# A change to a kernel

A Trainium2 kernel in raw Bass. Each change is traced through the code before it is run; then its result is given, and at the end why.

## The inputs

The reference program's inputs, by name, type and shape:

~~~text
L0_attn_x: float32 [8, 256, 256]
L0_attn_Wq: float32 [256, 2048]
L0_attn_Wk: float32 [256, 512]
L0_attn_Wv: float32 [256, 512]
L0_attn_Wo: float32 [2048, 256]
L0_attn_gq: float32 [128]
L0_attn_gk: float32 [128]
L0_ffn_gate_w: float32 [8, 256]
L0_ffn_w1: float32 [8, 176, 256]
L0_ffn_w2: float32 [8, 256, 176]
L0_ffn_w3: float32 [8, 176, 256]
L0_ffn_sw1: float32 [176, 256]
L0_ffn_sw2: float32 [256, 176]
L0_ffn_sw3: float32 [176, 256]
L0_ffn_expert_bias: float32 [8]
L0_c: float32 [8, 256]
L0_wmod: float32 [256, 1536]
L1_attn_w_q: float32 [128, 256]
L1_attn_w_k: float32 [128, 256]
L1_attn_w_v: float32 [128, 256]
L1_attn_w_o: float32 [256, 128]
L1_attn_gate: float32 [1]
L1_attn_M: float32 [128, 128]
L1_attn_z: float32 [128]
L1_ffn_norm_w: float32 [256]
L1_ffn_gate_w: float32 [16, 256]
L1_ffn_gate_b: float32 [16]
L1_ffn_w1: float32 [16, 512, 256]
L1_ffn_b1: float32 [16, 512]
L1_ffn_w2: float32 [16, 256, 256]
L1_ffn_b2: float32 [16, 256]
L1_c: float32 [8, 256]
L1_wmod: float32 [256, 1536]
~~~

## The kernel

This version passes the check below. Parts that the changes do not touch are left out, as marked.

~~~python
import numpy as np
import concourse.bass as bass
from concourse import mybir
from contextlib import ExitStack
ALU = mybir.AluOpType
ACT = mybir.ActivationFunctionType
AXX = mybir.AxisListType.X
F32 = mybir.dt.float32
BF16 = mybir.dt.bfloat16
U32 = mybir.dt.uint32
I32 = mybir.dt.int32
NB, NT, NU = 8, 16, 128
EXPERTS, TOPK = (8, 16), (2, 4)
# ... lines 14 to 19 stand in the diff
    for name, stages in {
        "kv_on_pe": "k_mm v_mm k_t", "kv_on_dve": "k_var k_n k_out", "kv_on_act": "k_sq v_out",
        "rsqrt_on_pool": "ln_rs k_rs q_rs f_rs", "norm_on_dve": "ln_var ln_x",
        "mod_on_pe": "mod_mm modc_mm", "mod_on_dve": "silu mod_out mod_clamp mod_one modc_out",
        "route_on_pe": "f_t f_gate f_rank s_mm s_t", "route_on_act": "f_sq f_src f_ht f_hb f_gb f_sig f_exp s_tanh s_at",
        "route_on_dve": "f_var f_top f_hot f_gw f_sum f_macc f_w f_pos s_act s_x",
        "dense_on_pe": "d_mm d_t d_y", "dense_on_act": "d_tanh d_at", "dense_on_dve": "d_act",
        "gain_on_pool": "f_gain f_x",
        "set_on_act": "silu_t gate_t", "set_on_dve": "b1_one gate zrow ones_v", "set_on_pool": "zeros zrow_0",
        "count_on_pe": "n_mm n_pre n_sel", "count_on_dve": "n_blk n_tab n_bi",
        "block_on_pe": "x_t h_mm y_mm", "block_on_act": "w_in x_out e_tanh", "block_on_dve": "e_a e_b e_g e_act y_out",
        "b2_on_pe": "g_t g_mm", "b2_on_dve": "g_add",
        "lin_on_pe": "qk_mm vv_mm ls_mm num o1_t wo1", "lin_on_dve": "el_min el_out ls_mask den o1", "lin_on_act": "el_exp vv_out o1_out",
        "res_on_dve": "res",
    }.items()
    for stage in stages.split()
}
# ... lines 37 to 45 stand in the diff
        "POOL": "y_add 1.6 zeros .3 w0_in 1.6 zrow_0 .5 ln_rs .75 k_rs 1.05 q_rs 1.05 f_rs .75 q_sq 1.08 f_mul 1.3 f_add 1.3 f_gain 1.1 f_x 1.15 f_send 1.2",
        "SP": "clear 2.0 w12 2.0 xb 1.2 w2x 1.2 store .1 bc .1 mod_store .1 acc_zero 2.8 zrow_store 2.0",
    }.items()
    for stage, weight in zip(stages.split()[::2], stages.split()[1::2])
}
HOP, LANDING = 0.2, {"bc": 5.0, "mod_store": 4.0, "clear": 14.0, "w12": 22.0, "xb": 3.2, "w2x": 3.5, "y_add": 4.0, "f_send": 3.0, "store": 4.0}
LANDED = {"x0": 4.5, "cT": 4.0, "wmA": 6.0, "wk": 10.0, "wv": 11.5, "wq": 17.0, "wo": 24.0, "x": 30.0, "wmB": 45.0, "wm1": 50.0, "sw": 55.0, "small1": 55.0, "tables": 20.0, "w0": 60.0}
# ... lines 53 to 55 left out
    def wait_ge(self, sem, value):
        if self.passed.get(sem.name, 0) < value:
            self.passed[sem.name] = value
            self.eng.wait_ge(sem, value)
# ... lines 60 to 65 left out
class Plan:
# ... lines 67 to 71 left out
    def add(self, stage, *key, slot=0, by=1, bank=None, first=False, last=False):
        k = (stage, *key)
        sem = SIGNAL.get(stage, stage), slot
# ... lines 75 to 139 left out
def do(stage, *key, **how):
    return {"do": (stage, *key), **how}
def lay_out():
# ... lines 143 to 150 left out
        bk = yield do("h_t", l, b, first=True, after=([("modc_out", 0)] + [("q_mm", 8 * b - 9)] * (b >= 2) if l == 0 else [("modc_out", 1)] + [("vv_mm", b - 1)] * (b > 0)))
        yield do("h_mod", l, b, bank=bk, last=True)
    def keys(b, t):
        bk = yield do("k_mm", b, t, first=True, after=[("h_mod", 0, b), ("in", "wk")])
# ... lines 155 to 158 left out
        bk = yield do("k_t", b, t, first=True, after=[("scores", 16 * (b - 1) - 1)] * (b >= 2))
        yield do("k_out", b, t, bank=bk, last=True)
    def values(b, t):
        bk = yield do("v_mm", b, t, first=True, after=[("h_mod", 0, b), ("in", "wv")] + [("pv", 16 * (b - 1) - 1)] * (b >= 2))
# ... lines 163 to 172 left out
        bk = yield do("modc_mm", 0, first=True, after=[("in", "wmA")])
# ... lines 174 to 222 left out
    def unit(u):
# ... lines 224 to 233 left out
        yield do("pv", u, bank=3 + u % 2, after=[("v_out", b, 0), ("v_out", b, 1)])
        yield do("o_out", u, bank=3 + u % 2, last=True, after=[("wo", u - 2)] * (u >= 2))
        yield do("wo", u, bank=5, first=(h == 0), after=[("in", "wo")] + [("wo", u - 1)] * (u > 0))
        if h == 0 and b + 1 < NB:
            p.chain(KV, att_kv(b + 1))
        if h == 15:
            yield do("res", 0, b, bank=5, last=True, after=[("bc", 0, b)])
            p.chain(EARLY, ffn0(b))
    def ffn0(b):
# ... lines 243 to 250 stand in the diff
        for i in range(2):
            p.chain(EARLY, shared(b, i))
        bk = yield do("f_gate", 0, b, first=True)
        yield do("f_sig", b, bank=bk, last=True)
        yield do("f_top", 0, b)
        yield do("f_hot", 0, b)
        yield do("f_gw", b, after=[("d_act", b - 1, 1, 7)] * prev)
# ... lines 258 to 262 left out
    def shared(b, i):
        bk = yield do("s_mm", b, i, first=True, after=[("f_ht", 0, b), ("in", "sw")] + [("s_x", b - 1, i)] * (b > 0))
        yield do("s_tanh", b, i, bank=bk)
        yield do("s_act", b, i, bank=bk, last=True)
        bk = yield do("s_t", b, i, first=True)
        yield do("s_at", b, i, bank=bk, last=True)
        bk = yield do("d_y", b, i, first=True, after=[("d_at", b, i, 0), ("d_at", b, i, 1)])
        yield do("s_x", b, i, bank=bk, last=True)
        if i == 1:
            if b + 3 < NB:
                yield do("bc", 0, b + 3, slot=b % 3, by=16, after=[("s_x", b, 0)], aside=True)
            p.chain(LATE, lin_attn(b))
# ... lines 275 to 287 stand in the diff
        f0 = yield do("qk_mm", b, first=True, aside=True)
        f1 = yield do("vv_mm", b, first=True)
        yield do("el_min", b, bank=f0, after=[("qk_mm", b)])
        yield do("el_exp", b, aside=True)
        yield do("vv_out", b, bank=f1, last=True, after=[("vv_mm", b)])
# ... lines 293 to 304 left out
        f0 = yield do("wo1", b, first=True, after=[("bc", 1, b)])
        yield do("res", 1, b, bank=f0, last=True)
        p.chain(LATE, ffn1(b))
    def ffn1(b):
# ... lines 309 to 316 stand in the diff
        yield do("f_src", b, after=[("f_send", 1, b - 1, 1, 3), ("f_t", 1, b - 1), ("g_t", b - 1)] * prev)
        yield do("f_gb", b, aside=True)
        bk = yield do("f_t", 1, b, first=True)
        yield do("f_ht", 1, b, bank=bk, last=True)
        bk = yield do("f_gate", 1, b, first=True)
        yield do("f_top", 1, b, bank=bk, last=True)
        yield do("f_exp", b, aside=True)
        yield do("f_hot", 1, b, after=[("f_rank", 1, b - 1)] * prev)
        yield do("f_sum", 1, b, after=[("f_exp", b)])
        bk = yield do("f_rank", 1, b, first=True, after=[("f_macc", 1, b - 1)] * prev, aside=True)
        yield do("f_macc", 1, b)
        if b in (PART - 1, NB - 1):
            p.chain(LATE, spread(b // (NB - 1)))
        yield do("f_w", 1, b)
        p.chain(LATE, offsets(b))
        yield do("f_pos", 1, b, bank=bk, last=True, after=[("f_rank", 1, b)])
        for i in range(2):
            for k in range(4):
                yield do("f_send", 1, b, i, k, slot=b % 4, by=16, aside=True, after=[("f_gb", b), ("clear", 2 * b + 1)])
    def offsets(b):
        bk = yield do("g_t", b, first=True)
        yield do("g_out", b, bank=bk, last=True, after=[("g_mm", b - 1)] * (b > 0))
        bk = yield do("g_mm", b, first=True)
# ... lines 340 to 346 left out
        bk = yield do("n_mm", part, first=True, after=[("s_x", PART - 1, 1)] + [("f_t", 1, NB - 1), ("f_gate", 1, NB - 1)] * part)
# ... lines 348 to 355 left out
        after = [("n_bi", 0), ("res", 0, NB - 1), ("store", PART - 1), ("f_send", 1, PART - 1, 1, 3)] + [("y_out", n - RINGS[0])] * (n >= RINGS[0])
# ... lines 357 to 422 left out
def build(nc, I, out):
    with ExitStack() as ctx:
# ... lines 425 to 428 left out
        LOADS = ("x0", "x1", "x2", "x3", "x4", "cT", "wmA", "wmB", "wm1", "ident", "wk", "wv", "wq", "wo", "gqk", "tables", "cb16", "sw", "small1", "bias", "w0")
        L = {k: ctx.enter_context(nc.semaphore(f"in_{k}")) for k in LOADS}
# ... lines 431 to 433 left out
        def done(stage, *key):
            slot, n = plan.value[(stage, *key)]
            return sems[slot], n
        def mine(stage, *key):
            return sems[plan.value[(stage, *key)][0]]
# ... lines 439 to 442 left out
        RA = sb("RA", [128, 16384])
        RB = sb("RB", [128, 12608])
        X = sb("X", [128, NT, 256])
        BC = sb("BC", [128, 6, 1024])
# ... lines 447 to 453 stand in the diff
        wo1 = RC[:, 6848:7104]
        def ra(a, n):
            return RA[:, a:a + n]
        def sc(a, n):
            return SC[:, a:a + n]
# ... lines 459 to 485 left out
        XB = (X[:, 0:12, :].rearrange("p t n -> p (t n)")[:, 0:530 * RINGS[0]].rearrange("p (r n) -> p r n", r=RINGS[0]),
              RC[:, 0:530 * RINGS[1]].rearrange("p (r n) -> p r n", r=RINGS[1]))
        F0, LA, F1 = 0, 5108, 7798
        hhT2 = tuple(sc(a, 512).rearrange("p (t c n) -> p t c n", t=2, c=2) for a in (F0, F1))
        xn2 = tuple(pair(sc(a + 512, 512)) for a in (F0, F1))
        hh2 = tuple(pair(sc(a + 1024, 512)) for a in (F0, F1))
        xsc = sc(F1 + 1536, 1058)
        sact = sc(F0 + 1536, 704).rearrange("p (r n) -> p r n", r=2)
# ... lines 494 to 501 stand in the diff
        V1, A1 = pair(sc(LA + 1536, 258)), sc(LA + 1794, 384)
        o1b, O1T = pair(e1[:, 0:256]), e1[:, 256:512]
        mrow, mtmp = SC[0:8, LA:LA + 1536], SC[0:8, F1 + 1024:F1 + 1536]
        zz = sc(F1, 256)
        ident = sb("ident", [128, 128])
        cb16 = sb("cb16", [128, 128 * 4], BF16)
        identb, triadd, ustrict, ones_b = (cb16[:, 128 * i:128 * i + 128] for i in range(4))
# ... lines 509 to 537 left out
        gh = sb("gh", [128, 2, 2, 8])
# ... lines 539 to 546 left out
        to = sb("to", [128, 3], U32)
# ... lines 548 to 570 left out
        def psum(stage, *key):
            return bank[plan.at[(stage, *key)]]
# ... lines 573 to 576 left out
        def modulate(eng, on, l, b):
# ... lines 578 to 580 left out
            if b:
                on.wait_ge(*(done("f_t", 0, b - 1) if l == 0 else done("f_x", b - 1)))
            eng.tensor_tensor(v["hh"], v["xn"], row(l, b, 512), ALU.mult).then_inc(mine("f_mul", l, b), 1)
        def shift(eng, on, l, b):
            v = route(l)
            on.wait_ge(*done("f_mul", l, b))
            eng.tensor_tensor(v["hh"], v["hh"], row(l, b, 256), ALU.add).then_inc(mine("f_add", l, b), 1)
# ... lines 588 to 595 left out
        def _(sp):
            on = Once(sp)
            sp.dma_start(cT[:, :, :, :].rearrange("p l c n -> p (l c n)"), I["cT"]).then_inc(L["cT"], 16)
            sp.dma_start(wmod[0][:, :, 0:512], wm[0][:, :, 0:512]).then_inc(L["wmA"], 16)
            sp.dma_start(Wk, I["L0_attn_Wk"].rearrange("(c p) n -> p c n", c=2)).then_inc(L["wk"], 16)
            sp.dma_start(Wv, I["L0_attn_Wv"].rearrange("(c p) n -> p c n", c=2)).then_inc(L["wv"], 16)
            sp.dma_start(Wq, I["L0_attn_Wq"].rearrange("(c p) n -> p c n", c=2)).then_inc(L["wq"], 16)
            sp.dma_start(X[:, 2:4, :], x_v[:, 2:4, :]).then_inc(L["x1"], 16)
            sp.dma_start(Wo, I["L0_attn_Wo"].rearrange("(h p) n -> p h n", p=128)).then_inc(L["wo"], 16)
# ... lines 605 to 610 left out
            sp.dma_start(wqkv, I["wqkv"].rearrange("(c p) n -> p c n", c=2)).then_inc(L["small1"], 16)
            sp.dma_start(wo1, I["wo1"]).then_inc(L["small1"], 16)
            sp.dma_start(sw13[:, :, :], I["sw13"].rearrange("(c p) n -> p c n", c=2)).then_inc(L["sw"], 16)
            sp.dma_start(sw2[:, :, :], I["sw2"].rearrange("(c p) n -> p c n", c=2)).then_inc(L["sw"], 16)
            sp.dma_start(gw0[:, :, :].rearrange("p c n -> p (c n)"), I["gw0"]).then_inc(L["sw"], 16)
            sp.dma_start(gw1[:, :, :].rearrange("p c n -> p (c n)"), I["gw1"]).then_inc(L["small1"], 16)
            sp.dma_start(gb1[:, :], I["L1_ffn_gate_b"].rearrange("(a n) -> a n", a=1).broadcast_to([128, 16])).then_inc(L["small1"], 16)
            sp.dma_start(nw[:, :], I["nw"]).then_inc(L["small1"], 16)
            sp.dma_start(b1[:, :, :].rearrange("p j e -> p (j e)"), I["b1"]).then_inc(L["bias"], 16)
            sp.dma_start(b2[:, :], I["L1_ffn_b2"]).then_inc(L["bias"], 16)
            sp.dma_start(Mz[:, 0:128], I["L1_attn_M"]).then_inc(L["small1"], 16)
            sp.dma_start(Mz[:, 128:129], I["L1_attn_z"].rearrange("(p a) -> p a", a=1)).then_inc(L["small1"], 16)
            sp.dma_start(gat[:, 0:1], I["L1_attn_gate"].rearrange("(a n) -> a n", a=1).broadcast_to([128, 1])).then_inc(L["small1"], 16)
# ... lines 624 to 626 left out
            def bc(l, b):
                on.wait_ge(*done("mod_store", l))
                if l == 0 and b < 3:
                    on.wait_ge(*done("mod_mm", 0, 2))
                elif l == 0 and b >= 3:
                    on.wait_ge(*done("s_x", b - 3, 1))
                    on.wait_ge(*done("f_add", 0, b - 3))
                elif l == 1 and b >= 2:
                    on.wait_ge(*done("f_gain", b - 2))
                    on.wait_ge(*done("f_gb", b - 2))
                    on.wait_ge(*done("f_add", 1, b - 2))
                else:
                    on.wait_ge(*done("modc_mm", 1))
# ... lines 640 to 650 left out
            def xb(n):
                if n < FIRST:
# ... lines 653 to 656 left out
                    on.wait_ge(*done("res", 0, NB - 1))
# ... lines 658 to 660 left out
                else:
# ... lines 662 to 666 left out
                    on.wait_ge(*done("wo1", NB - 1))
# ... lines 668 to 671 left out
            def w2x(n):
                on.wait_ge(*done("n_bi", n >= FIRST))
                on.wait_ge(*done("res", 0, NB - 1))
                on.wait_ge(*done("wo", NU - 1))
                if n >= 4:
                    on.wait_ge(*done("y_mm", n - 4))
                r = sp.value_load(table(0, n), min_val=0, max_val=15)
                sp.dma_start(W2[:, n % 4, :, :].rearrange("p c n -> p (c n)"), I["w2b"][bass.ds(r, 1), :, :].rearrange("a p n -> p (a n)")).then_inc(mine("w2x", n), 16)
            def w12():
                on.wait_ge(*done("wo", NU - 1))
                on.wait_ge(*done("res", 0, NB - 1))
                for q in range(4):
                    sp.dma_start(W1[:, 4 * q:4 * q + 4, :, :].rearrange("p e c n -> p (e c n)"), I["w1"][:, 4096 * q:4096 * q + 4096]).then_inc(mine("w12"), 16)
            def store(b):
                on.wait_ge(*done("f_x", b))
# ... lines 687 to 692 left out
            on.wait_ge(*done("store", NB - 1))
            on.wait_ge(*done("merge"))
        @block.tensor
        def _(pe):
# ... lines 697 to 701 left out
            def h_t(l, b):
# ... lines 703 to 709 left out
                m.then_inc(mine("h_t", l, b), 1)
            def k_mm(b, t):
                ps = psum("k_mm", b, t)
                on.wait_ge(*done("h_mod", 0, b))
# ... lines 714 to 717 left out
                m.then_inc(mine("k_mm", b, t), 1)
            def v_mm(b, t):
                ps = psum("v_mm", b, t)
                on.wait_ge(*done("h_mod", 0, b))
# ... lines 722 to 725 left out
                m.then_inc(mine("v_mm", b, t), 1)
            def k_t(b, t):
# ... lines 728 to 732 left out
                m.then_inc(mine("k_t", b, t), 1)
            def mod_mm(l, n):
# ... lines 735 to 741 left out
                m.then_inc(mine("mod_mm", l, n), 1)
            def modc_mm(l):
# ... lines 744 to 749 left out
                m.then_inc(mine("modc_mm", l), 1)
            def f_t(l, b):
                v = route(l)
                on.wait_ge(*done("f_add" if l == 0 else "f_src", *((l, b) if l == 0 else (b,))))
# ... lines 754 to 757 left out
                m.then_inc(mine("f_t", l, b), 1)
            def f_gate(l, b):
                v, E = route(l), EXPERTS[l]
                gw = (gw0, gw1)[l]
                on.wait_ge(*done("f_ht", l, b))
# ... lines 763 to 767 left out
                m.then_inc(mine("f_gate", l, b), 1)
            def f_rank(l, b):
# ... lines 770 to 781 left out
                m.then_inc(mine("f_rank", l, b), 1)
            def s_mm(b, i):
                v = route(0)
                on.wait_ge(*done("f_ht", 0, b))
                clear("s_mm", b, i)
                for c in range(2):
                    m = pe.matmul(psum("s_mm", b, i)[:, 0:352], v["hhT"][:, i, c, :], sw13[:, c, :], start=(c == 0), stop=(c == 1))
                m.then_inc(mine("s_mm", b, i), 1)
            def s_t(b, i):
                on.wait_ge(*done("s_act", b, i))
                clear("s_t", b, i)
                for c in range(2):
                    m = pe.transpose(psum("s_t", b, i)[0:88, c * 128:c * 128 + 128], sact[:, i, c * 88:c * 88 + 88], ident[:, :])
                m.then_inc(mine("s_t", b, i), 1)
            def d_mm(b, i, e):
                ps = psum("d_mm", b, i, e)
                on.wait_ge(*done("f_hb", 0, b))
                on.wait_ge(L["w0"], 32)
                clear("d_mm", b, i, e)
                for c in range(2):
                    m = pe.matmul(ps[:, 0:352], hhB[:, i, c, :], w13[:, c, e, :], start=(c == 0), stop=(c == 1))
# ... lines 803 to 815 stand in the diff
                on.wait_ge(*done("s_at", b, i))
                on.wait_ge(*done("d_at", b, i, 0))
                on.wait_ge(*done("d_at", b, i, 1))
# ... lines 819 to 828 stand in the diff
                clear("p_t", u)
                for n in range(3):
                    m = pe.transpose(psum("p_t", u)[:, n * 128:n * 128 + 128], P[:, u % 4, n * 128:n * 128 + 128], ident[:, :])
                m.then_inc(mine("p_t", u), 1)
            def scores(u):
# ... lines 834 to 843 left out
                pe.matmul(diagonal, identb, triadd.unsqueeze(1).broadcast_to([128, 2, 128]), start=False, stop=True, skip_group_check=True).then_inc(mine("scores", u), 1)
            def q_mm(p):
                b, h = p // 8, 2 * (p % 8)
                on.wait_ge(*done("h_mod", 0, b))
# ... lines 848 to 860 left out
            def pv(u):
# ... lines 862 to 864 left out
                on.wait_ge(*done("v_out", b, 0))
                on.wait_ge(*done("v_out", b, 1))
# ... lines 867 to 877 left out
            def n_mm(part):
                ps, Mt = psum("n_mm", part), Macc[:, (PART, NB)[part], :]
                on.wait_ge(*done("f_macc", 1, (PART, NB)[part] - 1))
                clear("n_mm", part)
                pe.matmul(ps[0:16, 0:1], Mt, ones_b[:, 0:1], start=True, stop=True)
                pe.matmul(ps[0:1, 16:32], ones_b[:, 0:1], Mt, start=True, stop=True).then_inc(mine("n_mm", part), 1)
            def n_pre(part):
                on.wait_ge(*done("n_blk", part))
                pe.matmul(psum("n_pre", part)[0:16, 40:41], ustrict[0:16, 0:16], spb[0:16, 0:1], start=True, stop=True).then_inc(mine("n_pre", part), 1)
            def n_sel(part):
# ... lines 888 to 891 left out
                pe.matmul(ps[0:1, 160:240], ecol[0:E, 0:1], w[0:E, 240:320], start=True, stop=True).then_inc(mine("n_sel", part), 1)
            def x_t(n):
# ... lines 894 to 897 left out
                m.then_inc(mine("x_t", n), 1)
            def h_mm(n):
                ps = psum("h_mm", n)
                on.wait_ge(*done("w_in", n))
                on.wait_ge(*done("x_out", n))
# ... lines 903 to 906 left out
                m.then_inc(mine("h_mm", n), 1)
            def y_mm(n):
# ... lines 909 to 914 left out
                m.then_inc(mine("y_mm", n), 1)
            def g_t(b):
# ... lines 917 to 921 left out
                m.then_inc(mine("g_t", b), 1)
            def g_mm(b):
                on.wait_ge(*done("g_out", b))
# ... lines 925 to 928 left out
                m.then_inc(mine("g_mm", b), 1)
            def qk_mm(b):
                ps = psum("qk_mm", b)
                on.wait_ge(*done("h_mod", 1, b))
# ... lines 933 to 983 left out
        def _(act):
            on = Once(act)
            act.dma_start(X[:, 0:2, :], x_v[:, 0:2, :]).then_inc(L["x0"], 16)
            act.dma_start(ident[:, :], I["ident"]).then_inc(L["ident"], 16)
# ... lines 988 to 992 left out
            def tables():
                for k, n in enumerate(("L0_attn_gq", "L0_attn_gk")):
                    act.dma_start(gqk[:, k:k + 1], I[n].rearrange("(p a) -> p a", a=1)).then_inc(L["gqk"], 16)
                for dst, name in ((iotaE[:, :], "iotaE"), (baseE[:, :], "base"), (ecol[:, :], "ecol"),
                                  (iotaB[:, :], "iotaB"), (tokid[:, :], "tokid"), (rowB[0:1, :], "rowB")):
                    act.dma_start(dst, I[name]).then_inc(L["tables"], 16)
                act.dma_start(ebias[:, :], I["L0_ffn_expert_bias"].rearrange("(a n) -> a n", a=1).broadcast_to([128, 8])).then_inc(L["tables"], 16)
            def h_mod(l, b):
                ps, dst = psum("h_mod", l, b), hT[:, b % 2, :, :] if l == 0 else h1
                on.wait_ge(*done("h_t", l, b))
# ... lines 1003 to 1009 left out
                m.then_inc(mine("h_mod", l, b), 1)
            def k_sq(b, t):
                ps = psum("k_sq", b, t)
                on.wait_ge(*done("k_mm", b, t))
                if (b, t) != (0, 0):
                    on.wait_ge(*done("k_sq", b - 1 + t, 1 - t))
# ... lines 1016 to 1020 left out
                m.then_inc(mine("k_sq", b, t), 1)
            def v_out(b, t):
                on.wait_ge(*done("v_mm", b, t))
                if b >= 2:
                    on.wait_ge(*done("pv", 16 * (b - 1) - 1))
                act.activation(Vt[:, b % 2, t, :], psum("v_out", b, t)[:, :], ACT.Copy).then_inc(mine("v_out", b, t), 1)
# ... lines 1027 to 1035 left out
            def p_tout(u):
# ... lines 1037 to 1039 left out
                act.activation(PT[:, u % 2, :], psum("p_tout", u)[:, 0:384], ACT.Copy).then_inc(mine("p_tout", u), 1)
            def p_norm(u):
# ... lines 1042 to 1045 left out
                act.activation(P[:, u % 4, 128:384], P[:, u % 4, 128:384], ACT.Copy, scale=s[:, 7:8]).then_inc(mine("p_norm", u), 1)
            def o_out(u):
# ... lines 1048 to 1050 left out
                act.activation(OT[:, u % 2, :], psum("o_out", u)[:, 0:256], ACT.Copy).then_inc(mine("o_out", u), 1)
# ... lines 1052 to 1054 left out
            def f_sq(b):
                v = route(1)
                on.wait_ge(*done("f_add", 1, b))
                for i in range(2):
                    m = act.activation(v["xn"][:, i, :], v["hh"][:, i, :], ACT.Square, accum_out=v["w"][:, i:i + 1])
                m.then_inc(mine("f_sq", b), 1)
            def f_src(b):
                v = route(1)
                on.wait_ge(*done("f_rs", b))
                if b:
                    on.wait_ge(*done("f_send", 1, b - 1, 1, 3))
                    on.wait_ge(*done("f_t", 1, b - 1))
                    on.wait_ge(*done("g_t", b - 1))
                for i in range(2):
                    m = act.activation(v["src"][:, i, 0:256], v["hh"][:, i, :], ACT.Copy, scale=v["w"][:, 4 + i:5 + i])
                m.then_inc(mine("f_src", b), 1)
            def f_gb(b):
# ... lines 1072 to 1074 left out
                act.activation(route(1)["src"][:, :, 273:529], row(1, b, 768), ACT.Copy, scale=0.5).then_inc(mine("f_gb", b), 1)
            def f_ht(l, b):
                v = route(l)
                ps = psum("f_ht", l, b)
                on.wait_ge(*done("f_t", l, b))
                if b:
                    on.wait_ge(*(done("s_mm", b - 1, 1) if l == 0 else done("f_gate", 1, b - 1)))
                if l == 0:
                    m = act.activation(v["hhT"].rearrange("p t c n -> p (t c n)"), ps[:, :], ACT.Copy)
                else:
                    on.wait_ge(L["small1"], 128)
                    for c in range(2):
                        m = act.activation(v["hhT"][:, :, c, :], ps[:, :].rearrange("p (t c n) -> p t c n", t=2, c=2)[:, :, c, :], ACT.Copy, scale=nw[:, c:c + 1])
                m.then_inc(mine("f_ht", l, b), 1)
            def f_hb(l, b):
                if b:
                    on.wait_ge(*done("d_mm", b - 1, 1, 6))
                    on.wait_ge(*done("d_mm", b - 1, 1, 7))
                act.activation(hhB.rearrange("p t c n -> p (t c n)"), psum("f_hb", l, b)[:, :], ACT.Copy).then_inc(mine("f_hb", l, b), 1)
            def d_tanh(b, i, e):
                r = e % 2
                on.wait_ge(*done("d_mm", b, i, e))
                on.wait_ge(*done("f_gw", b))
                if e >= 2:
                    on.wait_ge(*done("d_act", b, i, e - 2))
                elif b or i:
                    on.wait_ge(*done("d_act", b - 1 + i, 1 - i, 6 + r))
                act.activation(dt[:, r, :], psum("d_tanh", b, i, e)[:, 0:176], ACT.Tanh, scale=gh[:, i, 0, e:e + 1]).then_inc(mine("d_tanh", b, i, e), 1)
            def d_at(b, i, h):
# ... lines 1104 to 1110 stand in the diff
                act.activation(v["sc"], pair(psum("f_sig", b)[:, 0:16]), ACT.Tanh, scale=0.5).then_inc(mine("f_sig", b), 1)
            def f_exp(b):
                v = route(1)
                on.wait_ge(*done("f_top", 1, b))
                for i in range(2):
                    m = act.activation(v["gk"][:, i, :], v["v8"][:, i, 0:4], ACT.Exp, bias=v["w"][:, 88 + i:89 + i], accum_out=v["w"][:, 90 + i:91 + i])
                m.then_inc(mine("f_exp", b), 1)
            def s_tanh(b, i):
                on.wait_ge(*done("s_mm", b, i))
                act.activation(sact[:, i, 0:176], psum("s_tanh", b, i)[:, 0:176], ACT.Tanh, scale=0.5).then_inc(mine("s_tanh", b, i), 1)
            def s_at(b, i):
                on.wait_ge(*done("s_t", b, i))
                act.activation(actT[:, i, :, :], psum("s_at", b, i)[0:88, 0:256].rearrange("p (c n) -> p c n", c=2), ACT.Copy, scale=0.5).then_inc(mine("s_at", b, i), 1)
            def w_in(n):
# ... lines 1125 to 1127 left out
                if n >= 2:
                    on.wait_ge(*done("h_mm", n - 2))
# ... lines 1130 to 1132 left out
                m.then_inc(mine("w_in", n), 1)
            def x_out(n):
                on.wait_ge(*done("x_t", n))
                if n >= 2:
                    on.wait_ge(*done("h_mm", n - 2))
                act.activation(XT[:, n % 2, :], psum("x_out", n)[:, 0:256], ACT.Copy).then_inc(mine("x_out", n), 1)
            def e_tanh(n):
# ... lines 1140 to 1142 left out
                act.activation(AC[:, n % 2, :], AA[:, n % 2, :], ACT.Tanh, scale=0.851).then_inc(mine("e_tanh", n), 1)
            def g_out(b):
                on.wait_ge(*done("g_t", b))
                if b:
                    on.wait_ge(*done("g_mm", b - 1))
                act.activation(gT[:, :], psum("g_out", b)[0:16, 0:256], ACT.Copy).then_inc(mine("g_out", b), 1)
# ... lines 1149 to 1151 left out
            def vv_out(b):
# ... lines 1153 to 1156 left out
                act.activation(V1[:, :, 0:128], pair(psum("vv_out", b)[:, 0:256]), ACT.Copy).then_inc(mine("vv_out", b), 1)
            def o1_out(b):
# ... lines 1159 to 1161 left out
                act.activation(O1T, psum("o1_out", b)[:, 0:256], ACT.Copy).then_inc(mine("o1_out", b), 1)
# ... lines 1163 to 1170 left out
        def _(dve):
# ... lines 1172 to 1180 left out
            def modc_out(l):
                on.wait_ge(*done("modc_mm", l))
                dve.tensor_copy(modT[:, l, 0:2, :], pair(psum("modc_out", l)[:, 0:16])).then_inc(ch.sem, ch.up())
                dve.tensor_scalar(modT[:, l, 2:4, :], pair(psum("modc_out", l)[:, 16:32]), 1.0, None, ALU.add).then_inc(mine("modc_out", l), 1)
            def mod_out(l, n):
                on.wait_ge(*done("mod_mm", l, n))
# ... lines 1187 to 1219 left out
            def ln_x(k, b):
                j = 2 * b
                on.wait_ge(*done("ln_rs", k, b))
                if k == 0:
                    dst = xnA
                    if b:
                        on.wait_ge(*done("h_t", 0, b - 1))
                elif k == 2:
                    dst = xnL
                    on.wait_ge(*done("bc", 1, 0))
                    if b:
                        on.wait_ge(*done("h_t", 1, b - 1))
                        on.wait_ge(*done("res", 1, b - 1))
                else:
# ... lines 1234 to 1237 left out
                    if b:
                        on.wait_ge(*(done("f_mul", 0, b - 1) if k == 1 else done("f_sq", b - 1)))
# ... lines 1240 to 1242 left out
            def f_mul(l, b):
                if not (l == 0 and b < NB - 1):
                    modulate(dve, on, l, b)
            def f_add(l, b):
                if not (l == 0 and b < NB - 1):
                    shift(dve, on, l, b)
            def f_var(b):
                w = rt[:, 1, :]
                on.wait_ge(*done("f_sq", b))
                dve.tensor_scalar(w[:, 2:4], w[:, 0:2], 1.0 / 256, 1e-5, ALU.mult, ALU.add).then_inc(mine("f_var", b), 1)
            def f_top(l, b):
                v, E = route(l), EXPERTS[l]
                if l == 0:
                    on.wait_ge(*done("f_sig", b))
                    on.wait_ge(L["tables"], 112)
                    dve.tensor_scalar(v["sc"], v["sc"], 0.5, 0.5, ALU.mult, ALU.add).then_inc(ch.sem, ch.up())
                    on.wait_ge(ch.sem, ch.n)
                    dve.tensor_tensor(v["lg"], v["sc"], ebias[:, :].unsqueeze(1).broadcast_to([128, 2, E]), ALU.add).then_inc(ch.sem, ch.up())
                else:
                    on.wait_ge(*done("f_gate", l, b))
# ... lines 1263 to 1274 left out
            def f_hot(l, b):
# ... lines 1276 to 1284 left out
                if l == 1:
                    m.then_inc(ch.sem, ch.up())
                    on.wait_ge(ch.sem, ch.n)
                    if b:
                        on.wait_ge(*done("f_rank", l, b - 1))
                    m = dve.tensor_copy(v["Mj"][:, 0:2, :], v["pr"])
                m.then_inc(mine("f_hot", l, b), 1)
            def f_gw(b):
                v = route(0)
                on.wait_ge(*done("f_hot", 0, b))
                if b:
                    for e in (6, 7):
                        on.wait_ge(*done("d_act", b - 1, 1, e))
                dve.tensor_tensor(v["pr"], v["pr"], v["sc"], ALU.mult).then_inc(ch.sem, ch.up())
                on.wait_ge(ch.sem, ch.n)
# ... lines 1300 to 1312 stand in the diff
                dve.tensor_tensor(v["Mj"][:, 2, :], v["pr"][:, 0, :], v["pr"][:, 1, :], ALU.add).then_inc(ch.sem, ch.up())
                on.wait_ge(*done("f_exp", b))
                dve.reciprocal(v["w"][:, 92:94], v["w"][:, 90:92]).then_inc(mine("f_sum", l, b), 1)
            def f_macc(l, b):
# ... lines 1317 to 1322 left out
            def f_w(l, b):
# ... lines 1324 to 1327 left out
                on.wait_ge(*done("f_src", b))
# ... lines 1329 to 1333 left out
            def f_pos(l, b):
                v, E, K = route(l), EXPERTS[l], TOPK[l]
                on.wait_ge(*done("f_rank", l, b))
# ... lines 1337 to 1346 left out
            def s_act(b, i):
                a, ps = sact[:, i, :], psum("s_act", b, i)
                on.wait_ge(*done("s_tanh", b, i))
# ... lines 1350 to 1352 left out
            def s_x(b, i):
                a, j = sact[:, i, 0:256], 2 * b + i
                on.wait_ge(*done("d_y", b, i))
# ... lines 1356 to 1358 left out
            def k_var(b, t):
                on.wait_ge(*done("k_sq", b, t))
                dve.tensor_scalar(ss[:, t, 4:8], ss[:, t, 0:4], 1.0 / 128, 1e-6, ALU.mult, ALU.add).then_inc(mine("k_var", b, t), 1)
            def k_n(b, t):
                ps = psum("k_n", b, t)
                on.wait_ge(*done("k_rs", b, t))
                if b:
                    on.wait_ge(*done("k_t", b - 1, t))
# ... lines 1367 to 1371 left out
            def k_out(b, t):
                ps = psum("k_out", b, t)
                on.wait_ge(*done("k_t", b, t))
# ... lines 1375 to 1381 left out
            def g_add(b):
                hh = route(1)["hh"]
                on.wait_ge(*done("g_mm", b))
                on.wait_ge(*done("f_src", b))
# ... lines 1386 to 1417 left out
            def res(l, b):
# ... lines 1419 to 1421 left out
                if l == 1:
                    on.wait_ge(*done("h_t", 1, b))
# ... lines 1424 to 1431 left out
            def n_blk(part):
                ps, w, E = psum("n_blk", part), nw_[part], 16
                on.wait_ge(*done("n_mm", part))
                if part:
                    on.wait_ge(*done("f_t", 1, NB - 1))
                    on.wait_ge(*done("f_gate", 1, NB - 1))
                    dve.tensor_tensor(zi[0:1, 0:E], ps[0:1, 16:16 + E], baseE[0:1, 0:E], ALU.add).then_inc(ch.sem, ch.up())
                else:
                    on.wait_ge(*done("f_add", 0, PART - 1))
# ... lines 1441 to 1450 left out
            def n_tab(part):
                ps, w, E = psum("n_tab", part), nw_[part], 16
                on.wait_ge(*done("n_pre", part))
# ... lines 1454 to 1468 left out
            def n_bi(part):
                ps, w = psum("n_bi", part), nw_[part]
                on.wait_ge(*done("n_sel", part))
# ... lines 1472 to 1478 left out
            def e_a(n):
# ... lines 1480 to 1482 left out
                on.wait_ge(*done("h_mm", n))
# ... lines 1484 to 1488 left out
            def e_b(n):
                if n >= 3:
                    on.wait_ge(*done("y_mm", n - 3))
# ... lines 1492 to 1496 left out
            def e_g(n):
                r = n % 2
                on.wait_ge(*done("e_tanh", n))
# ... lines 1500 to 1504 left out
            def y_out(n):
                on.wait_ge(*done("y_mm", n))
# ... lines 1507 to 1558 left out
        def _(pool):
            on = Once(pool)
            pool.dma_start(cb16[:, :], I["cb16"]).then_inc(L["cb16"], 16)
            pool.dma_start(mask1[:, :], I["mask1"]).then_inc(L["cb16"], 16)
# ... lines 1563 to 1585 left out
            def f_mul(l, b):
                if l == 0 and b < NB - 1:
                    modulate(pool, on, l, b)
            def f_add(l, b):
                if l == 0 and b < NB - 1:
# ... lines 1591 to 1595 left out
            def f_x(b):
                x = X[:, 2 * b:2 * b + 2, :]
                on.wait_ge(*done("f_gain", b))
                pool.tensor_tensor(x, x, route(1)["hh"], ALU.add).then_inc(mine("f_x", b), 1)
            def f_send(l, b, i, k):
                on.wait_ge(*done("f_pos", 1, b))
                on.wait_ge(*done("f_w", 1, b))
                on.wait_ge(*done("f_gb", b))
                on.wait_ge(*done("clear", 2 * b))
                on.wait_ge(*done("clear", 2 * b + 1))
                pool.indirect_dma_start(xsD[:, :], bass.IndirectOffsetOnAxis(pu[:, i, k:k + 1], 0), route(1)["src"][:, i, 0:ROW], None).then_inc(mine("f_send", l, b, i, k), 16)
            def zeros():
                pool.memset(zz, 0.0).then_inc(mine("zeros"), 1)
# ... lines 1609 to 1615 stand in the diff
            def y_add(n):
                on.wait_ge(*done("y_out", n))
                on.wait_ge(*done("acc_zero"))
                on.wait_ge(*done("store", (PART if n < FIRST else NB) - 1))
# ... lines 1620 to 1629 left out
            run = {"ln_rs": ln_rs, "k_rs": k_rs, "q_rs": q_rs, "f_rs": f_rs, "q_sq": q_sq, "f_mul": f_mul, "f_add": f_add, "f_gain": f_gain, "f_x": f_x,
# ... lines 1631 to 1649 left out
def kernel(**inputs):
# ... lines 1651 to 1654 left out
                           "L0_ffn_expert_bias", "L0_wmod", "L1_wmod", "L1_attn_gate", "L1_attn_M", "L1_attn_z",
                           "L1_ffn_gate_b", "L1_ffn_b2")}
    f["cT"] = np.stack([a["L0_c"], a["L1_c"]]).reshape(2, 8, 2, 128).transpose(3, 0, 2, 1).reshape(128, 32)
    f["gw0"], f["gw1"] = (a[k].reshape(-1, 2, 128).transpose(2, 1, 0).reshape(128, -1) for k in ("L0_ffn_gate_w", "L1_ffn_gate_w"))
# ... lines 1659 to 1665 stand in the diff
    w1 = a["L1_ffn_w1"].reshape(16, 256, 2, 2, 128).transpose(4, 0, 3, 2, 1)
    f["w1"] = w1.reshape(128, 16384)
    f["w2b"] = a["L1_ffn_w2"].reshape(16, 256, 2, 128).transpose(0, 3, 2, 1).reshape(16, 128, 512)
    f["b1"] = a["L1_ffn_b1"].reshape(16, 2, 128, 2).transpose(2, 3, 1, 0).reshape(128, 64)
# ... lines 1670 to 1680 left out
~~~

## The check

Each version is built for the chip and then run in the instruction-level simulator with its race detector on. The run must end, and the outputs must be finite and agree with the reference within bounds. A version can fail by a data race, a semaphore race, a deadlock, NaN or inf, wrong values, a read of memory that it has not written, or a refusal by the build. The simulator fills memory that was never written with NaN and refuses most reads of bytes that still belong to an earlier tile.

## Change 1, to the kernel above

~~~diff
--- before.py
+++ after.py
@@ -14,6 +14,7 @@
 NBLK, REG, ROW = 79, 2048 + 128, 529
 FIRST, PART = 24, 6
 RINGS = 5, 11
+PIECES, INSIDE = (range(0, 6), range(6, 11)), (range(0, 5), range(4, 8))
 POOLED = (0, 6, 7)
 SIGNAL = {
     stage: name
@@ -37,9 +38,9 @@
 ENGINE = {
     stage: (engine, float(weight))
     for engine, stages in {
-        "PE": "n_mm .25 n_pre .2 n_sel .95 x_t .25 h_mm 1.8 y_mm .95 g_t .25 g_mm .95 h_t .45 k_mm 1.72 v_mm 1.72 k_t .45 mod_mm 1.72 modc_mm 3.6 f_t .45 f_gate .9 f_rank .4 s_mm 1.2 s_t .22 d_mm .3 d_t .5 d_y 2.7 "
+        "PE": "n_mm .25 n_pre .2 n_sel .95 x_t .25 h_mm 1.8 y_mm .95 g_t .25 g_mm .95 h_t .45 k_mm 1.72 v_mm 1.72 k_t .45 mod_mm 1.72 modc_mm 3.6 f_t .45 f_gate .9 f_rank .4 s_mm 1.2 s_t .22 d_mm .3 d_t .42 d_y 2.15 "
               "p_t .33 scores .78 q_mm 1.73 q_ss .9 pv .65 wo .87 qk_mm 1.73 vv_mm .87 ls_mm .65 num .56 o1_t .22 wo1 .87",
-        "ACT": "w_in 1.95 x_out .38 e_tanh .43 g_out .4 h_mod 1.05 k_sq 1.6 v_out .6 f_ht .62 f_hb .62 f_sig .2 f_sq .9 f_src .9 f_gb .6 f_exp .7 s_tanh .3 s_at .38 d_tanh .32 d_at .95 "
+        "ACT": "w_in 1.95 x_out .38 e_tanh .43 g_out .4 h_mod 1.05 k_sq 1.6 v_out .6 f_ht .62 f_hb .62 f_sig .2 f_sq .9 f_src .9 f_gb .6 f_exp .7 s_tanh .3 s_at .38 d_tanh .32 d_at .7 "
                "silu_t .3 gate_t .2 s_exp 1.15 p_tout .5 p_norm .82 o_out .4 el_exp .64 vv_out .4 o1_out .4",
         "DVE": "n_blk .9 n_tab 1.0 n_bi .5 e_a .65 e_b .7 e_g .43 e_act .43 y_out .5 g_add .75 silu .4 b1_one .1 gate .2 zrow .13 ones_v .06 mod_out .7 mod_clamp 1.5 mod_one .3 modc_out .3 ln_var 1.25 ln_x .76 f_var .2 f_top 1.05 f_hot .75 f_gw .5 f_sum .3 f_macc .2 f_w .9 f_pos .95 "
                "s_act .72 s_x .88 d_act .7 k_var .18 k_n .7 k_out .75 q_out .7 q_var .18 s_max .84 s_rec .18 res 1.7 el_min .7 el_out .7 ls_mask .56 den .65 o1 .7",
@@ -243,8 +244,8 @@
         prev = b > 0
         yield from norm(1, b)
         yield do("ln_x", 1, b, after=[("f_mul", 0, b - 1)] * prev)
-        yield do("f_mul", 0, b, after=[("f_t", 0, b - 1)] * prev)
-        yield do("f_add", 0, b)
+        yield do("f_mul", 0, b, slot=int(b == NB - 1), after=[("f_t", 0, b - 1)] * prev)
+        yield do("f_add", 0, b, slot=int(b == NB - 1))
         bk = yield do("f_t", 0, b, first=True, after=[("s_mm", b - 1, 1), ("d_mm", b - 1, 1, 6), ("d_mm", b - 1, 1, 7)] * prev)
         yield do("f_ht", 0, b, bank=bk)
         yield do("f_hb", 0, b, bank=bk, last=True, aside=True)
@@ -275,13 +276,13 @@
     def dense(b, i, r):
         before = [("d_act", b, 0, 6 + r)] if i else [("d_act", b - 1, 1, 6 + r)] * (b > 0)
         for e in range(r, 8, 2):
-            room = [("d_t", b, 0, e // 4)] if i else [("d_t", b - 1, 1, e // 4)] * (b > 0)
+            room = [("d_t", b - 1 + i, 1 - i, h) for h in range(2) if e in INSIDE[h] and (b or i)]
             bk = yield do("d_mm", b, i, e, first=True, after=[("f_hb", 0, b), ("f_gw", b)] + room + (before if e < 2 else []))
             yield do("d_tanh", b, i, e, bank=bk)
             yield do("d_act", b, i, e, bank=bk, last=True)
     def turned(b, i, h):
         was = [("d_y", b, 0)] if i else [("d_y", b - 1, 1)] * (b > 0)
-        bk = yield do("d_t", b, i, h, first=True, after=[("d_act", b, i, e) for e in range(4 * h, 4 * h + 4)] + was)
+        bk = yield do("d_t", b, i, h, first=True, after=[("d_act", b, i, e) for e in INSIDE[h]] + was)
         yield do("d_at", b, i, h, bank=bk, last=True)
     def lin_attn(b):
         yield from to_h(1, b, ("s_x", b, 0), *[("res", 1, b - 1)] * (b > 0))
@@ -309,8 +310,8 @@
         prev = b > 0
         yield from norm(3, b)
         yield do("ln_x", 3, b, after=[("acc_zero",)] * (b == 0) + [("f_sq", b - 1)] * prev)
-        yield do("f_mul", 1, b, after=[("f_x", b - 1)] * prev)
-        yield do("f_add", 1, b)
+        yield do("f_mul", 1, b, slot=1, after=[("f_x", b - 1)] * prev)
+        yield do("f_add", 1, b, slot=1)
         yield do("f_sq", b)
         yield do("f_var", b)
         yield do("f_rs", b)
@@ -447,7 +448,7 @@
         SC = sb("SC", [128, 10392])
         RC = RB[:, 5504:12608]
         w13 = RC[:, 0:2816].bitcast(BF16).rearrange("p (c e n) -> p c e n", c=2, e=8)
-        w2 = RC[0:88, 2816:4864].bitcast(BF16).rearrange("p (c e n) -> p c e n", c=2, e=8)
+        w2 = RC[:, 2816:4224].bitcast(BF16).rearrange("p (c n) -> p c n", c=11)
         sw13 = RC[:, 4864:5568].rearrange("p (c n) -> p c n", c=2)
         sw2 = RC[0:88, 5568:6080].rearrange("p (c n) -> p c n", c=2)
         wqkv = RC[:, 6080:6848].rearrange("p (c n) -> p c n", c=2)
@@ -494,8 +495,8 @@
         actT = SC[0:88, F0 + 2240:F0 + 2752].rearrange("p (r c n) -> p r c n", r=2, c=2)
         hhB = sc(F0 + 2752, 256).bitcast(BF16).rearrange("p (t c n) -> p t c n", t=2, c=2)
         dt = sc(F0 + 3008, 352).rearrange("p (r n) -> p r n", r=2)
-        dact = sc(F0 + 3360, 704).bitcast(BF16).rearrange("p (h e n) -> p h e n", h=2, e=4)
-        dactT = SC[0:88, F0 + 4064:F0 + 5088].bitcast(BF16).rearrange("p (h e c n) -> p h e c n", h=2, e=4, c=2)
+        dact = sc(F0 + 3360, 704).bitcast(BF16)
+        dactT = sc(F0 + 4064, 704).bitcast(BF16).rearrange("p (c n) -> p c n", c=11)
         nw_ = free[:, 0:400], sc(F1, 400)
         h1, s1T, xnL = pair(sc(LA, 512)), pair(sc(LA + 1024, 512)), pair(sc(LA + 2178, 512))
         e1 = sc(LA + 512, 512)
@@ -803,13 +804,12 @@
                 m.then_inc(mine("d_mm", b, i, e), 1)
             def d_t(b, i, h):
                 ps = psum("d_t", b, i, h)[:, :].bitcast(BF16)
-                on.wait_ge(*done("d_act", b, i, 4 * h + 2))
-                on.wait_ge(*done("d_act", b, i, 4 * h + 3))
+                for e in INSIDE[h][-2:]:
+                    on.wait_ge(*done("d_act", b, i, e))
                 on.wait_ge(L["cb16"], 32)
                 clear("d_t", b, i, h)
-                for e in range(4):
-                    for c in range(2):
-                        m = pe.transpose(ps[0:88, 256 * e + 128 * c:256 * e + 128 * c + 128], dact[:, h, e, 88 * c:88 * c + 88], identb)
+                for k, c in enumerate(PIECES[h]):
+                    m = pe.transpose(ps[:, 128 * k:128 * k + 128], dact[:, 128 * c:128 * c + 128], identb)
                 m.then_inc(mine("d_t", b, i, h), 1)
             def d_y(b, i):
                 ps = psum("d_y", b, i)
@@ -819,10 +819,8 @@
                 clear("d_y", b, i)
                 for c in range(2):
                     pe.matmul(ps[:, 0:256], actT[:, i, c, :], sw2[:, c, :], start=(c == 0), stop=False)
-                for h in range(2):
-                    for e in range(4):
-                        for c in range(2):
-                            m = pe.matmul(ps[:, 0:256], dactT[:, h, e, c, :], w2[:, c, 4 * h + e, :], start=False, stop=(h == 1 and e == 3 and c == 1))
+                for c in range(11):
+                    m = pe.matmul(ps[:, 0:256], dactT[:, c, :], w2[:, c, :], start=False, stop=(c == 10))
                 m.then_inc(mine("d_y", b, i), 1)
             def p_t(u):
                 on.wait_ge(*done("p_norm", u))
@@ -1104,7 +1102,7 @@
                 on.wait_ge(*done("d_t", b, i, h))
                 if b or i:
                     on.wait_ge(*done("d_y", b - 1 + i, 1 - i))
-                act.activation(dactT[:, h, :, :, :].rearrange("p e c n -> p (e c n)"), psum("d_at", b, i, h)[:, :].bitcast(BF16)[0:88, :], ACT.Copy).then_inc(mine("d_at", b, i, h), 1)
+                act.activation(dactT[:, PIECES[h][0]:PIECES[h][-1] + 1, :].rearrange("p c n -> p (c n)"), psum("d_at", b, i, h)[:, :].bitcast(BF16)[:, 0:128 * len(PIECES[h])], ACT.Copy).then_inc(mine("d_at", b, i, h), 1)
             def f_sig(b):
                 v = route(0)
                 on.wait_ge(*done("f_gate", 0, b))
@@ -1300,13 +1298,15 @@
                 dve.tensor_scalar(gh[:, :, 0, :], v["pr"], 0.5, None, ALU.mult).then_inc(ch.sem, ch.up())
                 dve.scalar_tensor_tensor(gh[:, :, 1, :], v["pr"], 0.5, v["pr"], ALU.mult, ALU.mult).then_inc(mine("f_gw", b), 1)
             def d_act(b, i, e):
-                r, h, ps = e % 2, e // 4, psum("d_act", b, i, e)
+                r, ps = e % 2, psum("d_act", b, i, e)
                 on.wait_ge(*done("d_tanh", b, i, e))
                 if b or i:
-                    on.wait_ge(*done("d_t", b - 1 + i, 1 - i, h))
+                    for h in range(2):
+                        if e in INSIDE[h]:
+                            on.wait_ge(*done("d_t", b - 1 + i, 1 - i, h))
                 dve.scalar_tensor_tensor(dt[:, r, :], dt[:, r, :], 1.0, ps[:, 0:176], ALU.add, ALU.mult).then_inc(ch.sem, ch.up())
                 on.wait_ge(ch.sem, ch.n)
-                dve.scalar_tensor_tensor(dact[:, h, e % 4, :], ps[:, 176:352], gh[:, i, 1, e:e + 1], dt[:, r, :], ALU.mult, ALU.mult).then_inc(mine("d_act", b, i, e), 1)
+                dve.scalar_tensor_tensor(dact[:, 176 * e:176 * e + 176], ps[:, 176:352], gh[:, i, 1, e:e + 1], dt[:, r, :], ALU.mult, ALU.mult).then_inc(mine("d_act", b, i, e), 1)
             def f_sum(l, b):
                 v = route(l)
                 on.wait_ge(*done("f_hot", l, b))
@@ -1609,7 +1609,7 @@
             def w0_in():
                 on.wait_ge(L["wo"], 16)
                 pool.dma_start(w13[:, :, :, :].rearrange("p c e n -> p c (e n)"), I["w13"].rearrange("(c p) n -> p c n", c=2)).then_inc(L["w0"], 16)
-                pool.dma_start(w2[:, :, :, :].rearrange("p c e n -> p c (e n)"), I["w2"].rearrange("(c p) n -> p c n", c=2)).then_inc(L["w0"], 16)
+                pool.dma_start(w2, I["w2"].rearrange("(c p) n -> p c n", p=128)).then_inc(L["w0"], 16)
             def zrow_0():
                 on.wait_ge(*done("modc_mm", 1))
                 pool.memset(zt, 0.0).then_inc(mine("zrow_0"), 1)
@@ -1659,7 +1659,7 @@
     f["sw13"] = np.concatenate([a["L0_ffn_sw1"], a["L0_ffn_sw3"]], 0).T
     f["sw2"] = a["L0_ffn_sw2"].T
     f["w13"] = np.concatenate([a["L0_ffn_w1"], a["L0_ffn_w3"]], 1).transpose(2, 0, 1).reshape(256, 8 * 352)
-    f["w2"] = a["L0_ffn_w2"].transpose(2, 0, 1).reshape(176, 8 * 256)
+    f["w2"] = a["L0_ffn_w2"].transpose(0, 2, 1).reshape(8 * 176, 256)
     f["wqkv"] = np.concatenate([a["L1_attn_w_q"], a["L1_attn_w_k"], a["L1_attn_w_v"]], 0).T
     f["nw"] = a["L1_ffn_norm_w"].reshape(2, 128).T
     f["wo1"] = a["L1_attn_w_o"].T
~~~

### Trace

1. Hunks in order.
   - Constants `PIECES` and `INSIDE` are added.
   - Planner weights change for `d_t`, `d_y` and `d_at`.
   - `f_mul`/`f_add` of layer 0 get `slot=int(b == NB - 1)`.
   - `dense` and `turned` take their predecessors from `INSIDE`.
   - `f_mul`/`f_add` of layer 1 get `slot=1`.
   - `w2` becomes 128 rows by 11 chunks at RC 2816:4224.
   - `dact` becomes flat, and `dactT` becomes 128 rows by 11 chunks.
   - `d_t` makes 6 or 5 full transposes, and `d_y` makes 11 matmuls.
   - `d_at` copies by piece group.
   - `d_act` writes at `176 * e` and waits by `INSIDE`.
   - The `w2` DMA and the host layout of `f["w2"]` change.

2. Do the pieces match the experts? 8 × 176 = 1408 = 11 × 128. Group 0 covers columns 0..767. Expert 4 owns 704..879, so experts 0..4 are needed, which is `range(0, 5)`. Group 1 covers 768..1407, so experts 4..7 are needed, which is `range(4, 8)`. The straddling expert appears in both.

3. Does `d_t` wait for enough? `for e in INSIDE[h][-2:]` gives experts 3 and 4 for h=0, and 6 and 7 for h=1. `dense` runs evens and odds as separate chains, each in order.
   - Expert 4 follows 0 and 2, and expert 3 follows 1.
   - Expert 6 follows 4, and expert 7 follows 5.
   - All `d_act` run on the Vector engine and share one counter, and `d_tanh` additionally waits on `d_act` of e-2.
   
   Every column read is therefore written. The planner lists the whole of `INSIDE[h]`, so both waits refer to instructions already placed.

4. Is `dact` overwritten too early? Trips:
   - (b,i)=(0,0): nothing earlier, no wait.
   - (0,1), e=0: waits `d_t(0,0,0)`.
   - (0,1), e=4: waits both `d_t(0,0,0)` and `d_t(0,0,1)`.
   - (0,1), e=5, columns 880..1055: only h=1 reads them, and h=1 is waited for.
   - (7,1), e=7: waits `d_t(7,0,1)`.
   
   While `d_t(b,i,0)` reads 0..767, expert 5 may be writing 880 and up, which is disjoint. The index `b - 1 + i, 1 - i` gives (b,0) for i=1 and (b-1,1) for i=0.

5. Could the new waits close a cycle? Expert 4 of trip k needs `d_t(k-1,1)`. That needs experts 4..7 of trip k-1, which need the `d_t` of k-2. `d_t(k,h)` also needs `d_y(k-1)`, which needs both `d_at` of k-1. Everything points backwards. The `room` list is a predecessor of `d_mm`, before that step takes its bank. A PSUM bank is thus not held by an expert whose transposes are still unplaced. For b=i=0, `(b or i)` empties the list.

6. Transposes. Input `dact[:, 128 * c:128 * c + 128]` is 128×128 bf16 against `identb`. The output is at `128 * k`, at most 768 bf16 columns = 1536 bytes, inside a 2 KiB bank. The Trainium skill's PSUM page says a 2-byte transpose writes aligned pairs, which is correct where runs are even and start on a 4-byte boundary; 256k bytes qualifies. It never accumulates, so clearing bits between pieces does no harm. `clear("d_t", b, i, h)` stays ahead of the writes; its body is not printed.

7. `d_at`: for h=0 the destination is chunks 0:6 = 768 columns, and the source is `0:128 * 6`. For h=1 it is chunks 6:11 = 640 columns on both sides. The destination is SBUF, so the narrow PSUM write rule does not apply. Rows 0..127 of both groups are written by the transposes, so no unwritten row is read. The overwrite of `dactT` waits for the previous `d_y`, as `on.wait_ge(*done("d_y", b - 1 + i, 1 - i))` still states.

8. `d_y`: two fp32 matmuls on 88 rows, with start on the first, then 11 bf16 ones on 128 rows, all into the same 128×256 output, with `stop=(c == 10)`. Both `d_at` waits are kept, and `dactT[:, c, :]` and `w2[:, c, :]` have matching K = 128. The accumulation flags clear only once, on the first matmul.

9. Is the pairing of values right? Chunk c, partition p of `dactT` holds flat column 128c+p, which is expert e, feature f with 176e+f. The old host line put axis 2 of size 176 first from (8, 256, 176). The new `transpose(0, 2, 1)` gives (8,176,256), whose row 176e+f is exactly that. The DMA `"(c p) n -> p c n", p=128` puts row 128c+p at partition p, chunk c. Destination and source are both 128×11×256. Dtype treatment goes through the Pool queue as in the printed line for `w13`, and casts are allowed there.

10. Space. `w2` is 1408 fp32 words = 2816 bf16 = 11 × 256, ending at RC 4224, below `sw13` at 4864. `dact` is 704 words = 1408 bf16, ending at F0+4064. `dactT` is 704 words, ending at 4768, below LA 5108. The newly touched rows are 88..127 of columns whose rows 0..87 were already used. No printed allocation lives in those rows alone, though several allocation lines are left out.

11. Is `w2` loaded before use? Both loads still increment `L["w0"]` by 16. `d_mm` waits for 32 on the same PE stream before `d_y` is issued. The count 32 is complete only when both DMAs have landed.

12. Slots. `f_mul`/`f_add` of layer 0 for b = 0..6 run on Pool; b=7 and all of layer 1 run on the Vector engine. With the new slots, slot 0 is incremented by Pool alone and slot 1 by the Vector engine alone. That matches `if l == 0 and b < NB - 1` on one side and `if not (...)` on the other. Can a wait go to the wrong counter? `done` and `mine` both read `plan.value`, so `ln_x(1,7)` waits on slot 0 for `f_mul(0,6)` and `shift(0,7)` on slot 1. The writer of `hh` for b=7 waits `f_t(0,6)`, which followed Pool's `f_add(0,6)`. Nothing printed leans on the old merged count. The creation of semaphores from the plan is not printed; `f_send` and `bc` already use slots the same way.

13. The weights alter the planned order. Waits in bodies name stages, and values come from that order. A missing wait masked by the old order would show here. For the touched stages none is seen, but the left-out bodies cannot be checked.

14. Weighing. No printed line yields a fault. The riskiest new access is expert 4's write across columns 704..879, read by both transpose groups. It is closed by the loop `if e in INSIDE[h]: on.wait_ge(*done("d_t", ...))` for the overwrite and by `INSIDE[h][-2:]` for the read. The residual risk is an ordering race elsewhere brought out by the re-planned order. The forecast is a pass.

Verdict before the run: it passes the check (chance of passing: 83 in 100).

### Result

The version passed the check. It also gave the right result on a Trainium2 chip.

## Why change 1 passed

A near version failed with a semaphore race:

~~~text
SemaphoreRace: DVE (I-13594) waits for semaphore $140 f_mul_0 >= 2, which can be met by DVE (I-13590) (incremented it to 2) and also by Pool (I-20444) (incremented it to 3): on hardware the wait may pass after either.
~~~

From that version to this one:

~~~diff
--- before.py
+++ after.py
@@ -245,6 +245,6 @@
         yield from norm(1, b)
         yield do("ln_x", 1, b, after=[("f_mul", 0, b - 1)] * prev)
-        yield do("f_mul", 0, b, after=[("f_t", 0, b - 1)] * prev)
-        yield do("f_add", 0, b)
+        yield do("f_mul", 0, b, slot=int(b == NB - 1), after=[("f_t", 0, b - 1)] * prev)
+        yield do("f_add", 0, b, slot=int(b == NB - 1))
         bk = yield do("f_t", 0, b, first=True, after=[("s_mm", b - 1, 1), ("d_mm", b - 1, 1, 6), ("d_mm", b - 1, 1, 7)] * prev)
         yield do("f_ht", 0, b, bank=bk)
@@ -311,6 +311,6 @@
         yield from norm(3, b)
         yield do("ln_x", 3, b, after=[("acc_zero",)] * (b == 0) + [("f_sq", b - 1)] * prev)
-        yield do("f_mul", 1, b, after=[("f_x", b - 1)] * prev)
-        yield do("f_add", 1, b)
+        yield do("f_mul", 1, b, slot=1, after=[("f_x", b - 1)] * prev)
+        yield do("f_add", 1, b, slot=1)
         yield do("f_sq", b)
         yield do("f_var", b)
@@ -1610,5 +1610,5 @@
                 on.wait_ge(L["wo"], 16)
                 pool.dma_start(w13[:, :, :, :].rearrange("p c e n -> p c (e n)"), I["w13"].rearrange("(c p) n -> p c n", c=2)).then_inc(L["w0"], 16)
-                pool.dma_start(w2, I["w2"].rearrange("(c p) n -> p c n", c=2)).then_inc(L["w0"], 16)
+                pool.dma_start(w2, I["w2"].rearrange("(c p) n -> p c n", p=128)).then_inc(L["w0"], 16)
             def zrow_0():
                 on.wait_ge(*done("modc_mm", 1))
~~~

The easiest place to break is the pair of counters for `f_mul` and `f_add`, since two engines issue those stages. Pool runs layer 0 for b = 0..6 (`if l == 0 and b < NB - 1`). The Vector engine runs b = 7 of layer 0 and all of layer 1.

Without slots, both engines increment one semaphore. The near run shows this: a DVE wait for `f_mul_0 >= 2` can be met by DVE I-13590 or by Pool I-20444. The waiter is likely `shift` for layer 1, with `on.wait_ge(*done("f_mul", l, b))`. If Pool's increment filled the count early, the add could start before the multiply had written `hh`. The rule behind the message: a wait races with an increment that it did not count when that increment is ordered neither after the wait nor after the increments that the wait counted.

Here `slot=int(b == NB - 1)` and `slot=1` split the counters. Slot 0 gets 7 increments, all from Pool. Slot 1 gets 9 (one plus eight), all from the Vector engine. `plan.value` supplies both semaphore and value, so waits follow the split. The last differing line, `p=128` for `c=2` in the `w2` DMA, touches neither counter: it gives the source the destination's 128×11×256 shape, and the message does not concern it.

The passing kernel before the change also had the unslotted lines. Likely its planned order kept the increments apart, but the planner's lines are left out.

The trace in hindsight. The forecast was right. Step 12 decided it: it matched each slot to one engine through the two run conditions, which is the property the near version lacked. It did not say that the unslotted form would race, and step 14 ranked expert 4's `dact` write as the riskiest access instead; the waits it quotes do close that one. Steps 6, 10, 12 and 13 touched left-out lines (the `clear` body, other allocations, semaphore creation, unseen bodies). The simulator pass settles these for the planned order that was built, and the chip run gave the right result. Step 13's doubt about an ordering race brought out by re-planning was apt: the near version had one, and this version does not.

To carry over. When a change shifts the planned order of a kernel whose compute stage can run on two engines, check that each semaphore slot of that stage is incremented by the compute instructions of one engine only, or that every increment a wait does not count is ordered after that wait or after the increments it counts.
